# Base value of the expert-phase progress semaphores in the raw Bass attention and MoE kernel

A Trainium2 kernel in raw Bass, reviewed for correctness before it was run.

## The reference

~~~python
import numpy as np
import jax
import jax.numpy as jnp
def _softmax(x, axis=-1):
    return jax.nn.softmax(x, axis=axis)
def _gelu(x):
    return jax.nn.gelu(x, approximate=True)
def _silu(x):
    return jax.nn.silu(x)
def _sigmoid(x):
    return jax.nn.sigmoid(x)
def _layernorm(x, axis=-1, eps=1e-05):
    m = jnp.mean(x, axis=axis, keepdims=True)
    v = jnp.var(x, axis=axis, keepdims=True)
    return (x - m) / jnp.sqrt(v + eps)
def _scatter_add(tgt, idx, src, axis=0):
    return tgt.at[idx].add(src)
def _segment_sum(src, seg, n):
    return jax.ops.segment_sum(src, seg, n)
kernel_name = 'mk_seq_preln_d1_jaxref_r8_290538'
def setup_inputs(seed: int=0):
    np.random.seed(seed)
    _w = jnp.asarray
    def _L0_attn_setup():
        import jax, jax.numpy as jnp
        import numpy as np
        NUM_HEADS = 16
        EPS = 1e-06
        def _split_heads(t, h):
            b, s, d = t.shape
            return t.reshape(b, s, h, d // h).transpose(0, 2, 1, 3)
        key = jax.random.key(seed)
        ks = jax.random.split(key, 6)
        b, s, d = (4, 512, 128)
        scale = 1.0 / np.sqrt(d)
        return {'x': jax.random.normal(ks[0], (b, s, d), dtype=jnp.float32), 'wq': jax.random.normal(ks[1], (d, d), dtype=jnp.float32) * scale, 'wk': jax.random.normal(ks[2], (d, d), dtype=jnp.float32) * scale, 'wv': jax.random.normal(ks[3], (d, d), dtype=jnp.float32) * scale, 'wo': jax.random.normal(ks[4], (d, d), dtype=jnp.float32) * scale, 'bo': jnp.zeros((d,), dtype=jnp.float32)}
    _L0_attn_in = _L0_attn_setup()
    def _L0_ffn_setup():
        import jax, jax.numpy as jnp
        import numpy as np
        S, B, H, F, E, K = (256, 2, 128, 256, 8, 2)
        def _moe_forward(hidden_states, router_w, w1, b1, w2, b2):
            s, b, h = hidden_states.shape
            T = s * b
            x = hidden_states.reshape(T, h)
            logits = jnp.einsum('th,eh->te', x, router_w)
            topk_logits, topk_idx = jax.lax.top_k(logits, K)
            probs = jax.nn.softmax(topk_logits, axis=-1)
            combine = jnp.zeros((T, E), dtype=x.dtype)
            combine = combine.at[jnp.arange(T)[:, None], topk_idx].add(probs.astype(x.dtype))
            hmid = jnp.einsum('th,efh->etf', x, w1) + b1[:, None, :]
            hmid = jax.nn.gelu(hmid, approximate=False)
            y = jnp.einsum('etf,ehf->eth', hmid, w2) + b2[:, None, :]
            out = jnp.einsum('eth,te->th', y, combine)
            return out.reshape(s, b, h)
        key = jax.random.key(seed)
        ks = jax.random.split(key, 6)
        std = 0.02
        return {'hidden_states': jax.random.normal(ks[0], (S, B, H), dtype=jnp.float32), 'router_w': jax.random.normal(ks[1], (E, H), dtype=jnp.float32) * std, 'w1': jax.random.normal(ks[2], (E, F, H), dtype=jnp.float32) * (1.0 / np.sqrt(H)), 'b1': jnp.zeros((E, F), dtype=jnp.float32), 'w2': jax.random.normal(ks[3], (E, H, F), dtype=jnp.float32) * (1.0 / np.sqrt(F)), 'b2': jnp.zeros((E, H), dtype=jnp.float32)}
    _L0_ffn_in = _L0_ffn_setup()
    _d = {'L0_attn_x': _L0_attn_in['x'], 'L0_attn_wq': _L0_attn_in['wq'], 'L0_attn_wk': _L0_attn_in['wk'], 'L0_attn_wv': _L0_attn_in['wv'], 'L0_attn_wo': _L0_attn_in['wo'], 'L0_attn_bo': _L0_attn_in['bo'], 'L0_ffn_router_w': _L0_ffn_in['router_w'], 'L0_ffn_w1': _L0_ffn_in['w1'], 'L0_ffn_b1': _L0_ffn_in['b1'], 'L0_ffn_w2': _L0_ffn_in['w2'], 'L0_ffn_b2': _L0_ffn_in['b2']}
    _x0 = _d['L0_attn_x']
    _d['L0_attn_x'] = jax.random.normal(jax.random.fold_in(jax.random.key(seed), 1), (4, 1024, 128), dtype=_x0.dtype)
    del _x0
    return _d
def reference(L0_attn_x, L0_attn_wq, L0_attn_wk, L0_attn_wv, L0_attn_wo, L0_attn_bo, L0_ffn_router_w, L0_ffn_w1, L0_ffn_b1, L0_ffn_w2, L0_ffn_b2):
    def _L0_attn_ref(x, wq, wk, wv, wo, bo):
        import jax, jax.numpy as jnp
        import numpy as np
        NUM_HEADS = 16
        EPS = 1e-06
        def _split_heads(t, h):
            b, s, d = t.shape
            return t.reshape(b, s, h, d // h).transpose(0, 2, 1, 3)
        h = NUM_HEADS
        q = _split_heads(x @ wq.T, h)
        k = _split_heads(x @ wk.T, h)
        v = _split_heads(x @ wv.T, h)
        qf = jax.nn.elu(q) + 1.0
        kf = jax.nn.elu(k) + 1.0
        k_sum = jnp.sum(kf, axis=-2)
        denom = jnp.sum(qf * k_sum[:, :, None, :], axis=-1, keepdims=True) + EPS
        kv = jnp.einsum('bhsd,bhse->bhde', kf, v)
        q_kv = jnp.einsum('bhsd,bhde->bhse', qf, kv)
        out = q_kv / denom
        b, _, s, dh = out.shape
        out = out.transpose(0, 2, 1, 3).reshape(b, s, h * dh)
        return out @ wo.T + bo
    def _L0_ffn_ref(hidden_states, router_w, w1, b1, w2, b2):
        import jax, jax.numpy as jnp
        import numpy as np
        S, B, H, F, E, K = (256, 2, 128, 256, 8, 2)
        def _moe_forward(hidden_states, router_w, w1, b1, w2, b2):
            s, b, h = hidden_states.shape
            T = s * b
            x = hidden_states.reshape(T, h)
            logits = jnp.einsum('th,eh->te', x, router_w)
            topk_logits, topk_idx = jax.lax.top_k(logits, K)
            probs = jax.nn.softmax(topk_logits, axis=-1)
            combine = jnp.zeros((T, E), dtype=x.dtype)
            combine = combine.at[jnp.arange(T)[:, None], topk_idx].add(probs.astype(x.dtype))
            hmid = jnp.einsum('th,efh->etf', x, w1) + b1[:, None, :]
            hmid = jax.nn.gelu(hmid, approximate=False)
            y = jnp.einsum('etf,ehf->eth', hmid, w2) + b2[:, None, :]
            out = jnp.einsum('eth,te->th', y, combine)
            return out.reshape(s, b, h)
        return _moe_forward(hidden_states, router_w, w1, b1, w2, b2)
    x = L0_attn_x
    x = x + _L0_attn_ref(_layernorm(x, axis=-1), L0_attn_wq, L0_attn_wk, L0_attn_wv, L0_attn_wo, L0_attn_bo)
    x = x + _L0_ffn_ref(_layernorm(x, axis=-1), L0_ffn_router_w, L0_ffn_w1, L0_ffn_b1, L0_ffn_w2, L0_ffn_b2)
    return x
_drawn_inputs = setup_inputs
def setup_inputs(seed=0):
    import zlib
    import numpy as np
    out = dict(_drawn_inputs(seed))
    spreads = {'L0_attn_bo': (0.0, 0.1), 'L0_ffn_b1': (0.0, 0.1), 'L0_ffn_b2': (0.0, 0.1)}
    factors = {}
    for name, (base, spread) in spreads.items():
        noise = np.random.default_rng([zlib.crc32(name.encode()), seed]).standard_normal(out[name].shape)
        drawn = base * np.exp(spread * noise) if base else spread * noise
        out[name] = jnp.asarray(drawn.astype(out[name].dtype))
    for name, factor in factors.items():
        out[name] = (out[name] * factor).astype(out[name].dtype)
    return out
~~~

## The kernel before

This version passed the check below.

~~~python
from contextlib import ExitStack
import concourse.bass as bass
from concourse import mybir
P = 128
F32 = mybir.dt.float32
F32R = mybir.dt.float32r
ALU = mybir.AluOpType
ACT = mybir.ActivationFunctionType
AX_X = mybir.AxisListType.X
ds = bass.ds
LN_EPS = 1e-5
DEN_EPS = 1e-6
BELOW_ALL = -3.0e38
def attention_moe_program(nc, x, wqT, wkvT, woT, bo, routerT, w1T, b1T, w2T, b2T, out):
    B, S, D = x.shape
    E = routerT.shape[1]
    F = w1T.shape[1] // E
    FC = F // P
    TPB = S // P
    HALF = TPB // 2
    NH = 16
    DH = D // NH
    HW = HALF * P
    assert D == P and HW == 512 and TPB * E <= P
    with ExitStack() as ctx:
        def sb(name, shape, dt=F32):
            return ctx.enter_context(nc.sbuf_tensor(name, shape, dt))
        def ps(name, shape):
            return ctx.enter_context(nc.psum_tensor(name, shape, F32))
        def sem(name):
            return ctx.enter_context(nc.semaphore(name))
        wq_sb = sb("wq_sb", [P, D])
        wkv_sb = sb("wkv_sb", [P, 2, D])
        wo_sb = sb("wo_sb", [P, D])
        bo_sb = sb("bo_sb", [P, D])
        router_sb = sb("router_sb", [P, E])
        w1_sb = sb("w1_sb", [P, E * F])
        w1_hi = sb("w1_hi", [P, E * F], F32R)
        w1_lo = sb("w1_lo", [P, E * F], F32R)
        b1_sb = sb("b1_sb", [P, E * FC])
        w2_sb = sb("w2_sb", [P, E * FC, D])
        b2_sb = sb("b2_sb", [P, E])
        ident = sb("ident", [P, P])
        head_mask = sb("head_mask", [P, P])
        head_cols = sb("head_cols", [P, NH])
        rank = sb("rank", [P, TPB, E])
        minus_half = sb("minus_half", [P, TPB])
        x_sb = sb("x_sb", [P, B * TPB * D])
        ln1_parts = sb("ln1_parts", [P, TPB, 6])
        ln1_mv = sb("ln1_mv", [P, TPB, 2])
        ln1_ve = sb("ln1_ve", [P, TPB])
        ln1_rstd = sb("ln1_rstd", [P, TPB])
        xn1 = sb("xn1", [P, TPB, D])
        xn1T = sb("xn1T", [P, 2, HW])
        exp_q = sb("exp_q", [P, 2, HW])
        qfT = sb("qfT", [P, 2, HW])
        exp_k = sb("exp_k", [P, 2, HW])
        kf = sb("kf", [P, TPB, D])
        v_ones = sb("v_ones", [P, TPB, D + 4])
        kv_heads = sb("kv_heads", [P, D])
        ksum_heads = sb("ksum_heads", [P, NH])
        den = sb("den", [P, TPB * NH])
        rden = sb("rden", [P, TPB, NH])
        att = sb("att", [P, TPB, D])
        attT = sb("attT", [P, 2, HW])
        ln2_parts = sb("ln2_parts", [P, TPB, 6])
        ln2_mv = sb("ln2_mv", [P, TPB, 2])
        ln2_ve = sb("ln2_ve", [P, TPB])
        ln2_rstd = sb("ln2_rstd", [P, TPB])
        xn2 = sb("xn2", [P, TPB, D])
        xn2T = sb("xn2T", [P, TPB * P])
        xn2_hi = sb("xn2_hi", [P, B * TPB * P], F32R)
        xn2_lo = sb("xn2_lo", [P, B * TPB * P], F32R)
        logits = sb("logits", [P, TPB, E])
        rt_a = sb("rt_a", [P, TPB, E])
        rt_b = sb("rt_b", [P, TPB, E])
        first = sb("first", [P, TPB, E])
        second = sb("second", [P, TPB, E])
        top1 = sb("top1", [P, TPB])
        top2 = sb("top2", [P, TPB])
        best = sb("best", [P, TPB])
        gap = sb("gap", [P, TPB])
        tanh_gap = sb("tanh_gap", [P, TPB])
        prob1 = sb("prob1", [P, TPB])
        prob2 = sb("prob2", [P, TPB])
        combine = sb("combine", [P, TPB, E])
        combineT = sb("combineT", [TPB * E, P])
        combine_all = sb("combine_all", [P, 2, E, HW])
        hidden = sb("hidden", [P, 2, FC, HW])
        scaled = sb("scaled", [P, 2, HW])
        acc = sb("acc", [P, 2, HW])
        combine_dram = nc.dram_tensor("combine_dram", [B * TPB * E, P], F32, kind="Internal").ap()
        work = [ps("work0", [P, 512]), ps("work1", [P, 512])]
        kv_ps = ps("kv_ps", [P, 512])
        h_ps = [[ps(f"h_ps{s}{c}", [P, 512]) for c in range(FC)] for s in range(2)]
        y_ps = ps("y_ps", [P, 512])
        den_ps = kv_ps[:, 256:256 + TPB * NH]
        logit_ps = kv_ps[:, 384:384 + TPB * E]
        combT_ps = kv_ps[0:TPB * E, 0:P]
        NAMES = """w_attn w_moe x_in consts zeros
            split passed
            ln1_parts_done ln1_mv_done ln1_ve_done ln1_rstd_done xn1_done xn1T_ps xn1T_done bo_added
            q_ps exp_q_done exp_q_min qf_done k_ps exp_k_done exp_k_min kf_done v_ps v_done
            kv_sum kv_done num_ps den_done rden_done att_done attT_ps attT_done x1_ps x1_done
            ln2_parts_done ln2_mv_done ln2_ve_done ln2_rstd_done xn2_done xn2T_ps xn2_hi_done xn2T_done xn2_lo_done
            logit_done route gap_done tanh_done combine_done combT_done combT_copied comb_stored comb_in0 comb_in1
            h_done gelu_done y_done scaled_done acc_done outT_done out_done out_stored""".split()
        s = {n: sem(n) for n in NAMES}
        def wait_apart(eng, name, value):
            eng.wait_ge(s[name], value)
            eng.sem_inc(s["passed"], 1)
        def token_cols(b, j, n):
            return ds((b * TPB + j) * P, n * P)
        x_dram = x.rearrange("b (p j) d -> b p (j d)", j=TPB)
        out_dram = out.rearrange("b (p j) d -> b p (j d)", j=TPB)
        def load_x(sp, b):
            if isinstance(b, int):
                src = x_dram[b]
            else:
                src = x_dram[ds(b, 1)].rearrange("o p n -> (o p) n")
            sp.dma_start(x_sb[:, token_cols(b, 0, TPB)], src).then_inc(s["x_in"], 16)
        def spread_combine(sp, b, half):
            src = combine_dram[ds(b * (TPB * E) + half * HALF * E, HALF * E), :]
            src = src.rearrange("(j e) p -> e j p", e=E)
            for e in range(E):
                sp.dma_start(combine_all[:, half, e, :].rearrange("q (j p) -> q j p", p=P),
                             src[e:e + 1].broadcast_to([P, HALF, P])).then_inc(s[f"comb_in{half}"], 16)
        def store_out(sp, b, half):
            sp.wait_ge(s["out_done"], b * 2 + half + 1)
            if isinstance(b, int):
                dst = out_dram[b][:, half * HALF * D:(half + 1) * HALF * D]
            else:
                dst = out_dram[ds(b, 1)].rearrange("o p n -> (o p) n")[:, half * HALF * D:(half + 1) * HALF * D]
            sp.dma_start(dst, x_sb[:, token_cols(b, half * HALF, HALF)]).then_inc(s["out_stored"], 16)
        def store_combine(sp, b):
            sp.wait_ge(s["combT_copied"], b + 1)
            sp.dma_start(combine_dram[ds(b * (TPB * E), TPB * E), :], combineT[:, :]).then_inc(s["comb_stored"], 16)
            sp.wait_ge(s["comb_stored"], b * 16 + 16)
        def dve_ln_stats(dve, b, which):
            src_cols = x_sb
            parts, mv = (ln1_parts, ln1_mv) if which == 1 else (ln2_parts, ln2_mv)
            for j in range(TPB):
                last = nc.vector.bn_stats(parts[:, j, :], src_cols[:, token_cols(b, j, 1)])
            last.then_inc(s[f"ln{which}_parts_done"], 1)
            wait_apart(dve, f"ln{which}_parts_done", b + 1)
            for j in range(TPB):
                last = nc.vector.bn_aggr(mv[:, j, :], parts[:, j, :])
            last.then_inc(s[f"ln{which}_mv_done"], 1)
        def pool_rstd(pool, b, which):
            mv, ve, rstd = (ln1_mv, ln1_ve, ln1_rstd) if which == 1 else (ln2_mv, ln2_ve, ln2_rstd)
            wait_apart(pool, f"ln{which}_mv_done", b + 1)
            nc.gpsimd.tensor_scalar(ve[:, :], mv[:, :, 1], LN_EPS, None, ALU.add).then_inc(s[f"ln{which}_ve_done"], 1)
            pool.wait_ge(s[f"ln{which}_ve_done"], b + 1)
            nc.gpsimd.tensor_tensor(rstd[:, :], ve[:, :], minus_half[:, :], ALU.pow).then_inc(s[f"ln{which}_rstd_done"], 1)
        def dve_ln_apply(dve, b, which):
            mv, rstd, xn, done = (ln1_mv, ln1_rstd, xn1, "xn1_done") if which == 1 else (ln2_mv, ln2_rstd, xn2, "xn2_done")
            dve.wait_ge(s[f"ln{which}_rstd_done"], b + 1)
            for j in range(TPB):
                last = nc.vector.tensor_scalar(xn[:, j, :], x_sb[:, token_cols(b, j, 1)], mv[:, j, 0:1], rstd[:, j:j + 1],
                                               ALU.subtract, ALU.mult)
                if j % HALF == HALF - 1:
                    last.then_inc(s[done], 1)
        def pe_transpose_half(dst, src, half):
            for j in range(HALF):
                last = nc.tensor.transpose(dst[:, j * P:(j + 1) * P], src[:, half * HALF + j, :], ident[:, :])
            return last
        class Pe:
            def __init__(self, pe, b):
                self.pe, self.b = pe, b
            def norm1_transposed(self, h):
                pe, b = self.pe, self.b
                pe.wait_ge(s["xn1_done"], b * 2 + h + 1)
                if not isinstance(b, int) or b > 0:
                    pe.wait_ge(s["xn2_lo_done"], b * 2 - 1 + h)
                    pe.wait_ge(s["xn2T_done"], b * 2 - 1 + h)
                pe_transpose_half(work[h], xn1, h).then_inc(s["xn1T_ps"], 1)
            def queries(self, h):
                pe, b = self.pe, self.b
                pe.wait_ge(s["xn1T_done"], b * 2 + h + 1)
                nc.tensor.matmul(work[h][:, :], wq_sb[:, :], xn1T[:, h, :], start=True, stop=True).then_inc(s["q_ps"], 1)
            def keys(self, h):
                pe, b = self.pe, self.b
                pe.wait_ge(s["qf_done"], b * 2 + h + 1)
                for j in range(HALF):
                    last = nc.tensor.matmul(work[h][:, j * P:(j + 1) * P], xn1T[:, h, j * P:(j + 1) * P], wkv_sb[:, 0, :],
                                            start=True, stop=True)
                last.then_inc(s["k_ps"], 1)
            def values(self, h):
                pe, b = self.pe, self.b
                pe.wait_ge(s["kf_done"], b * 2 + h + 1)
                for j in range(HALF):
                    last = nc.tensor.matmul(work[h][:, j * P:(j + 1) * P], xn1T[:, h, j * P:(j + 1) * P], wkv_sb[:, 1, :],
                                            start=True, stop=True)
                last.then_inc(s["v_ps"], 1)
            def kv_sums(self):
                pe, b = self.pe, self.b
                pe.wait_ge(s["v_done"], b * 2 + 2)
                if not isinstance(b, int) or b > 0:
                    pe.wait_ge(s["combT_copied"], b)
                for j in range(TPB):
                    last = nc.tensor.matmul(kv_ps[:, 0:D + 1], kf[:, j, :], v_ones[:, j, 0:D + 1],
                                            start=(j == 0), stop=(j == TPB - 1))
                last.then_inc(s["kv_sum"], 1)
            def numerators(self, h):
                pe, b = self.pe, self.b
                pe.wait_ge(s["kv_done"], b + 1)
                for j in range(HALF):
                    t = h * HALF + j
                    q = qfT[:, h, j * P:(j + 1) * P]
                    nc.tensor.matmul(den_ps[:, t * NH:(t + 1) * NH], q, ksum_heads[:, :], start=True, stop=True)
                    last = nc.tensor.matmul(work[h][:, j * P:(j + 1) * P], q, kv_heads[:, :], start=True, stop=True)
                last.then_inc(s["num_ps"], 1)
            def att_transposed(self, h):
                pe, b = self.pe, self.b
                pe.wait_ge(s["att_done"], b * 2 + h + 1)
                pe_transpose_half(work[h], att, h).then_inc(s["attT_ps"], 1)
            def out_projection(self, h):
                pe, b = self.pe, self.b
                pe.wait_ge(s["attT_done"], b * 2 + h + 1)
                for j in range(HALF):
                    last = nc.tensor.matmul(work[h][:, j * P:(j + 1) * P], attT[:, h, j * P:(j + 1) * P], wo_sb[:, :],
                                            start=True, stop=True)
                last.then_inc(s["x1_ps"], 1)
            def norm2_transposed(self, h):
                pe, b = self.pe, self.b
                pe.wait_ge(s["xn2_done"], b * 2 + h + 1)
                pe_transpose_half(work[h], xn2, h).then_inc(s["xn2T_ps"], 1)
            def router(self):
                pe, b = self.pe, self.b
                pe.wait_ge(s["xn2T_done"], b * 2 + 2)
                for t in range(TPB):
                    last = nc.tensor.matmul(logit_ps[:, t * E:(t + 1) * E], xn2T[:, t * P:(t + 1) * P], router_sb[:, :],
                                            start=True, stop=True)
                last.then_inc(s["logit_done"], 1)
            def combine_transposed(self):
                pe, b = self.pe, self.b
                wait_apart(pe, "combine_done", b + 1)
                nc.tensor.transpose(combT_ps, combine[:, :, :].rearrange("p j e -> p (j e)"), ident[:, :])\
                    .then_inc(s["combT_done"], 1)
        class Act:
            def __init__(self, act, b):
                self.act, self.b = act, b
            def norm1_copy(self, h):
                self.act.wait_ge(s["xn1T_ps"], self.b * 2 + h + 1)
                nc.scalar.activation(xn1T[:, h, :], work[h][:, :], ACT.Copy).then_inc(s["xn1T_done"], 1)
            def exp_queries(self, h):
                self.act.wait_ge(s["q_ps"], self.b * 2 + h + 1)
                nc.scalar.activation(exp_q[:, h, :], work[h][:, :], ACT.Exp).then_inc(s["exp_q_done"], 1)
            def exp_keys(self, h):
                self.act.wait_ge(s["k_ps"], self.b * 2 + h + 1)
                nc.scalar.activation(exp_k[:, h, :], work[h][:, :], ACT.Exp).then_inc(s["exp_k_done"], 1)
            def values_copy(self, h):
                self.act.wait_ge(s["v_ps"], self.b * 2 + h + 1)
                nc.scalar.activation(v_ones[:, h * HALF:(h + 1) * HALF, 0:D],
                                     work[h][:, :].rearrange("p (j d) -> p j d", d=D), ACT.Copy).then_inc(s["v_done"], 1)
            def att_copy(self, h):
                self.act.wait_ge(s["attT_ps"], self.b * 2 + h + 1)
                nc.scalar.activation(attT[:, h, :], work[h][:, :], ACT.Copy).then_inc(s["attT_done"], 1)
            def norm2_copies(self, h):
                self.act.wait_ge(s["xn2T_ps"], self.b * 2 + h + 1)
                nc.scalar.activation(xn2_hi[:, token_cols(self.b, h * HALF, HALF)], work[h][:, :], ACT.Copy)\
                    .then_inc(s["xn2_hi_done"], 1)
                nc.scalar.activation(xn2T[:, h * HW:(h + 1) * HW], work[h][:, :], ACT.Copy).then_inc(s["xn2T_done"], 1)
            def tanh(self):
                self.act.wait_ge(s["gap_done"], self.b + 1)
                nc.scalar.activation(tanh_gap[:, :], gap[:, :], ACT.Tanh, scale=0.5).then_inc(s["tanh_done"], 1)
            def combine_copy(self):
                self.act.wait_ge(s["combT_done"], self.b + 1)
                if not isinstance(self.b, int) or self.b > 0:
                    self.act.wait_ge(s["comb_stored"], self.b * 16)
                nc.scalar.activation(combineT[:, :], combT_ps, ACT.Copy).then_inc(s["combT_copied"], 1)
        def pool_clamp(pool, b, which, h):
            buf = exp_q if which == "q" else exp_k
            wait_apart(pool, f"exp_{which}_done", b * 2 + h + 1)
            nc.gpsimd.tensor_scalar(buf[:, h, :], buf[:, h, :], 1.0, None, ALU.min).then_inc(s[f"exp_{which}_min"], 1)
        def pool_add_bo(pool, b):
            pool.wait_ge(s["xn1_done"], b * 2 + 2)
            for j in range(TPB):
                cols = x_sb[:, token_cols(b, j, 1)]
                last = nc.gpsimd.tensor_tensor(cols, cols, bo_sb[:, :], ALU.add)
            last.then_inc(s["bo_added"], 1)
        def dve_features(dve, b, which, h):
            buf, dst, done = (exp_q, qfT[:, h, :], "qf_done") if which == "q" else (exp_k, kf[:, h * HALF:(h + 1) * HALF, :], "kf_done")
            dve.wait_ge(s[f"exp_{which}_min"], b * 2 + h + 1)
            src, e = work[h][:, :], buf[:, h, :]
            if which == "k":
                dst = dst.rearrange("p j d -> p (j d)")
            nc.vector.scalar_tensor_tensor(dst, src, 0.0, e, ALU.max, ALU.add).then_inc(s[done], 1)
        def dve_kv(dve, b):
            dve.wait_ge(s["kv_sum"], b + 1)
            nc.vector.tensor_tensor(kv_heads[:, :], kv_ps[:, 0:D], head_mask[:, :], ALU.mult)
            nc.vector.tensor_scalar(ksum_heads[:, :], head_cols[:, :], kv_ps[:, D:D + 1], None, ALU.mult).then_inc(s["kv_done"], 1)
        def dve_den(dve, b):
            dve.wait_ge(s["num_ps"], b * 2 + 2)
            nc.vector.tensor_scalar(den[:, :], den_ps, DEN_EPS, None, ALU.add).then_inc(s["den_done"], 1)
            dve.wait_ge(s["den_done"], b + 1)
            nc.vector.reciprocal(rden[:, :, :].rearrange("p j n -> p (j n)"), den[:, :]).then_inc(s["rden_done"], 1)
            dve.wait_ge(s["rden_done"], b + 1)
        def dve_att(dve, b, h):
            r = rden[:, h * HALF:(h + 1) * HALF, :].rearrange("p j n -> p (j n)").unsqueeze(2).broadcast_to([P, HALF * NH, DH])
            nc.vector.tensor_tensor(att[:, h * HALF:(h + 1) * HALF, :].rearrange("p j (n e) -> p (j n) e", e=DH),
                                    work[h][:, :].rearrange("p (m e) -> p m e", e=DH), r, ALU.mult).then_inc(s["att_done"], 1)
        def dve_x1(dve, b, h):
            dve.wait_ge(s["x1_ps"], b * 2 + h + 1)
            if h == 0:
                dve.wait_ge(s["bo_added"], b + 1)
            cols = x_sb[:, token_cols(b, h * HALF, HALF)]
            nc.vector.tensor_tensor(cols, work[h][:, :], cols, ALU.add).then_inc(s["x1_done"], 1)
        def dve_norm2_lo(dve, b, h):
            cols = token_cols(b, h * HALF, HALF)
            dve.wait_ge(s["xn2T_done"], b * 2 + h + 1)
            nc.vector.tensor_tensor(xn2_lo[:, cols], work[h][:, :], xn2_hi[:, cols].bitcast(F32), ALU.subtract)\
                .then_inc(s["xn2_lo_done"], 1)
        ROUTE = 14
        def dve_route(dve, b):
            count = [0]
            def landed(ins):
                count[0] += 1
                ins.then_inc(s["route"], 1)
                dve.wait_ge(s["route"], b * ROUTE + count[0])
            def over_experts(a):
                return a[:, :].unsqueeze(2).broadcast_to([P, TPB, E])
            V = nc.vector
            dve.wait_ge(s["logit_done"], b + 1)
            landed(V.tensor_copy(logits[:, :, :].rearrange("p j e -> p (j e)"), logit_ps))
            def choose(values, top, chosen):
                landed(V.reduce_max(top[:, :], values[:, :, :], AX_X))
                landed(V.tensor_tensor(rt_a[:, :, :], values[:, :, :], over_experts(top), ALU.is_equal))
                landed(V.tensor_tensor(rt_a[:, :, :], rt_a[:, :, :], rank[:, :, :], ALU.mult))
                landed(V.reduce_max(best[:, :], rt_a[:, :, :], AX_X))
                landed(V.tensor_tensor(chosen[:, :, :], rt_a[:, :, :], over_experts(best), ALU.is_equal))
            choose(logits, top1, first)
            landed(V.scalar_tensor_tensor(rt_b[:, :, :], first[:, :, :], BELOW_ALL, logits[:, :, :], ALU.mult, ALU.add))
            choose(rt_b, top2, second)
            V.tensor_tensor(gap[:, :], top1[:, :], top2[:, :], ALU.subtract).then_inc(s["gap_done"], 1)
            dve.wait_ge(s["tanh_done"], b + 1)
            V.tensor_scalar(prob1[:, :], tanh_gap[:, :], 0.5, 0.5, ALU.mult, ALU.add)
            landed(V.tensor_scalar(prob2[:, :], tanh_gap[:, :], -0.5, 0.5, ALU.mult, ALU.add))
            V.tensor_tensor(first[:, :, :], first[:, :, :], over_experts(prob1), ALU.mult)
            landed(V.tensor_tensor(second[:, :, :], second[:, :, :], over_experts(prob2), ALU.mult))
            V.tensor_tensor(combine[:, :, :], first[:, :, :], second[:, :, :], ALU.add).then_inc(s["combine_done"], 1)
            assert count[0] == ROUTE
        def pe_hidden(pe, b, h, e):
            n = (b * 2 + h) * E + e
            if e == 0:
                pe.wait_ge(s["xn2_lo_done"], b * 2 + h + 1)
            if h or e or not isinstance(b, int) or b:
                pe.wait_ge(s["gelu_done"], (n - 1) * FC)
            cols = token_cols(b, h * HALF, HALF)
            for c in range(FC):
                w = slice((e * FC + c) * P, (e * FC + c + 1) * P)
                dst = h_ps[e % 2][c][:, :]
                nc.tensor.matmul(dst, w1_hi[:, w], xn2_hi[:, cols], start=True, stop=False)
                nc.tensor.matmul(dst, w1_lo[:, w], xn2_hi[:, cols], start=False, stop=False)
                nc.tensor.matmul(dst, w1_hi[:, w], xn2_lo[:, cols], start=False, stop=True).then_inc(s["h_done"], 1)
        def act_gelu(act, b, h, e):
            n = (b * 2 + h) * E + e
            if h or e or not isinstance(b, int) or b:
                act.wait_ge(s["y_done"], n - 1)
            for c in range(FC):
                act.wait_ge(s["h_done"], n * FC + c + 1)
                i = e * FC + c
                nc.scalar.activation(hidden[:, e % 2, c, :], h_ps[e % 2][c][:, :], ACT.Gelu, bias=b1_sb[:, i:i + 1])\
                    .then_inc(s["gelu_done"], 1)
        def pe_output(pe, b, h, e):
            n = (b * 2 + h) * E + e
            pe.wait_ge(s["scaled_done"], n)
            if h == 1 and e == 1:
                pe.wait_ge(s["out_done"], b * 2 + 1)
            if h == 0 and e == 0:
                pe.wait_ge(s["out_done"], b * 2)
            for c in range(FC):
                pe.wait_ge(s["gelu_done"], n * FC + c + 1)
                last = nc.tensor.matmul(y_ps[:, :], w2_sb[:, e * FC + c, :], hidden[:, e % 2, c, :],
                                        start=(c == 0), stop=(c == FC - 1))
            last.then_inc(s["y_done"], 1)
        def dve_scale(dve, b, h, e):
            n = (b * 2 + h) * E + e
            dve.wait_ge(s["y_done"], n + 1)
            if e == 0:
                dve.wait_ge(s[f"comb_in{h}"], (b + 1) * E * 16)
            if e in (1, 2) and (h > 0 or not isinstance(b, int) or b > 0):
                dve.wait_ge(s["acc_done"], (b * 2 + h) * (E - 1))
            if e > 2:
                dve.wait_ge(s["acc_done"], (b * 2 + h) * (E - 1) + e - 2)
            dst = acc[:, h, :] if e == 0 else scaled[:, e % 2, :]
            nc.vector.scalar_tensor_tensor(dst, y_ps[:, :], b2_sb[:, e:e + 1], combine_all[:, h, e, :], ALU.add, ALU.mult)\
                .then_inc(s["scaled_done"], 1)
        def pool_sum(pool, b, h, e):
            if e == 0:
                return
            pool.wait_ge(s["scaled_done"], (b * 2 + h) * E + e + 1)
            if e > 1:
                pool.wait_ge(s["acc_done"], (b * 2 + h) * (E - 1) + e - 1)
            nc.gpsimd.tensor_tensor(acc[:, h, :], acc[:, h, :], scaled[:, e % 2, :], ALU.add).then_inc(s["acc_done"], 1)
        def pe_out_transposed(pe, b, h):
            pe.wait_ge(s["acc_done"], (b * 2 + h + 1) * (E - 1))
            pe.wait_ge(s["scaled_done"], (b * 2 + h + 1) * E + 1 - h)
            for j in range(HALF):
                last = nc.tensor.transpose(y_ps[:, j * P:(j + 1) * P], acc[:, h, j * P:(j + 1) * P], ident[:, :])
            last.then_inc(s["outT_done"], 1)
        def dve_out(dve, b, h):
            dve.wait_ge(s["outT_done"], b * 2 + h + 1)
            cols = x_sb[:, token_cols(b, h * HALF, HALF)]
            nc.vector.tensor_tensor(cols, y_ps[:, :], cols, ALU.add).then_inc(s["out_done"], 1)
        block = ctx.enter_context(nc.Block())
        @block.sync
        def _(sp):
            load_x(sp, 0)
            for dst, src in ((wq_sb[:, :], wqT), (wkv_sb[:, :, :].rearrange("p a d -> p (a d)"), wkvT), (wo_sb[:, :], woT),
                             (bo_sb[:, :], bo.rearrange("(o d) -> o d", o=1).broadcast_to([P, D])), (router_sb[:, :], routerT)):
                sp.dma_start(dst, src).then_inc(s["w_attn"], 16)
            sp.dma_start(w1_sb[:, :], w1T).then_inc(s["w_moe"], 16)
            for dst, src in ((b1_sb[:, :], b1T), (w2_sb[:, :, :].rearrange("p a d -> p (a d)"), w2T), (b2_sb[:, :], b2T)):
                sp.dma_start(dst, src).then_inc(s["w_moe"], 16)
            sp.wait_ge(s["x_in"], 16)
            load_x(sp, 1)
            store_combine(sp, 0)
            spread_combine(sp, 0, 0)
            spread_combine(sp, 0, 1)
            with sp.Fori(1, B - 1) as b:
                sp.wait_ge(s["x_in"], b * 16 + 16)
                load_x(sp, b + 1)
                store_combine(sp, b)
                for half in range(2):
                    sp.wait_ge(s["scaled_done"], ((b - 1) * 2 + half + 1) * E)
                    spread_combine(sp, b, half)
                    store_out(sp, b - 1, half)
            store_combine(sp, B - 1)
            for half in range(2):
                sp.wait_ge(s["scaled_done"], ((B - 2) * 2 + half + 1) * E)
                spread_combine(sp, B - 1, half)
                store_out(sp, B - 2, half)
            for half in range(2):
                store_out(sp, B - 1, half)
            sp.wait_ge(s["out_stored"], 2 * B * 16)
        @block.gpsimd
        def _(pool):
            g = nc.gpsimd
            g.memset(ident[:, :], 0.0)
            g.memset(head_mask[:, :], 1.0)
            g.memset(head_cols[:, :], 1.0)
            g.memset(minus_half[:, :], -0.5)
            for e in range(E):
                g.memset(rank[:, :, e], float(E - e))
            g.memset(v_ones[:, :, D:D + 1], 1.0).then_inc(s["zeros"], 1)
            pool.wait_ge(s["zeros"], 1)
            g.affine_select(out=ident[:, :], in_=ident[:, :], compare_op=ALU.not_equal, fill=1.0, base=0,
                            pattern=[[-1, P]], channel_multiplier=1)
            m = head_mask[:, :].rearrange("p (n e) -> p n e", e=DH)
            g.affine_select(out=m, in_=m, compare_op=ALU.is_ge, fill=0.0, base=0,
                            pattern=[[-DH, NH], [0, DH]], channel_multiplier=1)
            g.affine_select(out=head_cols[:, :], in_=head_cols[:, :], compare_op=ALU.is_ge, fill=0.0, base=0,
                            pattern=[[-DH, NH]], channel_multiplier=1).then_inc(s["zeros"], 1)
            pool.wait_ge(s["zeros"], 2)
            g.affine_select(out=m, in_=m, compare_op=ALU.is_ge, fill=0.0, base=DH - 1,
                            pattern=[[DH, NH], [0, DH]], channel_multiplier=-1)
            g.affine_select(out=head_cols[:, :], in_=head_cols[:, :], compare_op=ALU.is_ge, fill=0.0, base=DH - 1,
                            pattern=[[DH, NH]], channel_multiplier=-1).then_inc(s["consts"], 1)
            def experts(b_moe, b_att):
                for i in range(2 * E):
                    if b_att is not None:
                        if i == 0:
                            pool_rstd(pool, b_att, 1)
                        if i == 2:
                            pool_clamp(pool, b_att, "q", 0)
                            pool_clamp(pool, b_att, "q", 1)
                        if i == 4:
                            pool_clamp(pool, b_att, "k", 0)
                            pool_clamp(pool, b_att, "k", 1)
                        if i == 6:
                            pool_add_bo(pool, b_att)
                        if i == 9:
                            pool_rstd(pool, b_att, 2)
                    pool_sum(pool, b_moe, *divmod(i, E))
            pool.wait_ge(s["w_attn"], 80)
            pool_rstd(pool, 0, 1)
            for which in "qk":
                pool_clamp(pool, 0, which, 0)
                pool_clamp(pool, 0, which, 1)
            pool_add_bo(pool, 0)
            pool_rstd(pool, 0, 2)
            with pool.Fori(1, B) as b:
                experts(b - 1, b)
            experts(B - 1, None)
        @block.scalar
        def _(act):
            act.wait_ge(s["w_moe"], 64)
            nc.scalar.activation(w1_hi[:, :], w1_sb[:, :], ACT.Copy).then_inc(s["split"], 1)
            def experts(b_moe, b_att, more):
                a = Act(act, b_att)
                for i in range(2 * E):
                    if i + 1 < 2 * E:
                        act_gelu(act, b_moe, *divmod(i + 1, E))
                    elif more:
                        act_gelu(act, b_moe + 1, 0, 0)
                    if b_att is None:
                        continue
                    for h in range(2):
                        if i == 1:
                            a.norm1_copy(h)
                        if i == 2:
                            a.exp_queries(h)
                        if i == 4:
                            a.exp_keys(h)
                        if i == 5:
                            a.values_copy(h)
                        if i == 8:
                            a.att_copy(h)
                        if i == 10:
                            a.norm2_copies(h)
                    if i == 12:
                        a.tanh()
                    if i == 13:
                        a.combine_copy()
            a = Act(act, 0)
            for step in (a.norm1_copy, a.exp_queries, a.exp_keys, a.values_copy, a.att_copy, a.norm2_copies):
                step(0)
                step(1)
            a.tanh()
            a.combine_copy()
            act_gelu(act, 0, 0, 0)
            with act.Fori(1, B) as b:
                experts(b - 1, b, True)
            experts(B - 1, None, False)
        @block.vector
        def _(dve):
            def norm2_stats(b):
                wait_apart(dve, "x1_done", b * 2 + 2)
                dve_ln_stats(dve, b, 2)
            def experts(b_moe, b_att):
                for i in range(2 * E):
                    h, e = divmod(i, E)
                    dve_scale(dve, b_moe, h, e)
                    if h == 1 and e == 0:
                        dve_out(dve, b_moe, 0)
                    if b_att is None:
                        continue
                    if i == 0:
                        wait_apart(dve, "x_in", b_att * 16 + 16)
                        dve_ln_stats(dve, b_att, 1)
                        dve_ln_apply(dve, b_att, 1)
                    if i == 3:
                        dve_features(dve, b_att, "q", 0)
                        dve_features(dve, b_att, "q", 1)
                    if i == 4:
                        dve_features(dve, b_att, "k", 0)
                        dve_features(dve, b_att, "k", 1)
                    if i == 6:
                        dve_kv(dve, b_att)
                    if i == 7:
                        dve_den(dve, b_att)
                        dve_att(dve, b_att, 0)
                        dve_att(dve, b_att, 1)
                    if i == 8:
                        dve_x1(dve, b_att, 0)
                        dve_x1(dve, b_att, 1)
                    if i == 9:
                        norm2_stats(b_att)
                        dve_ln_apply(dve, b_att, 2)
                    if i == 10:
                        dve_norm2_lo(dve, b_att, 0)
                        dve_norm2_lo(dve, b_att, 1)
                    if i == 11:
                        dve_route(dve, b_att)
                dve_out(dve, b_moe, 1)
            dve.wait_ge(s["consts"], 1)
            dve.wait_ge(s["x_in"], 16)
            dve_ln_stats(dve, 0, 1)
            dve_ln_apply(dve, 0, 1)
            dve.wait_ge(s["split"], 1)
            nc.vector.tensor_tensor(w1_lo[:, :], w1_sb[:, :], w1_hi[:, :].bitcast(F32), ALU.subtract).then_inc(s["split"], 1)
            for which in "qk":
                dve_features(dve, 0, which, 0)
                dve_features(dve, 0, which, 1)
            dve_kv(dve, 0)
            dve_den(dve, 0)
            dve_att(dve, 0, 0)
            dve_att(dve, 0, 1)
            dve_x1(dve, 0, 0)
            dve_x1(dve, 0, 1)
            norm2_stats(0)
            dve_ln_apply(dve, 0, 2)
            dve_norm2_lo(dve, 0, 0)
            dve_norm2_lo(dve, 0, 1)
            dve_route(dve, 0)
            with dve.Fori(1, B) as b:
                experts(b - 1, b)
            experts(B - 1, None)
        @block.tensor
        def _(pe):
            def experts(b_moe, b_att, more):
                a = Pe(pe, b_att)
                for i in range(2 * E):
                    h, e = divmod(i, E)
                    if i + 1 < 2 * E:
                        pe_hidden(pe, b_moe, *divmod(i + 1, E))
                    elif more:
                        pe_hidden(pe, b_moe + 1, 0, 0)
                    if b_att is not None:
                        for g in range(2):
                            if i == 4:
                                a.keys(g)
                            if i == 7:
                                a.numerators(g)
                            if i == 8:
                                a.att_transposed(g)
                        if i == 13:
                            a.combine_transposed()
                    pe_output(pe, b_moe, h, e)
                    if h == 1 and e == 0:
                        pe_out_transposed(pe, b_moe, 0)
                    if b_att is not None:
                        for g in range(2):
                            if i == 1:
                                a.norm1_transposed(g)
                            if i == 2:
                                a.queries(g)
                            if i == 5:
                                a.values(g)
                            if i == 8:
                                a.out_projection(g)
                            if i == 10:
                                a.norm2_transposed(g)
                        if i == 6:
                            a.kv_sums()
                        if i == 11:
                            a.router()
                pe_out_transposed(pe, b_moe, 1)
            pe.wait_ge(s["consts"], 1)
            pe.wait_ge(s["w_attn"], 80)
            a = Pe(pe, 0)
            for step in (a.norm1_transposed, a.queries, a.keys, a.values):
                step(0)
                step(1)
            a.kv_sums()
            for step in (a.numerators, a.att_transposed, a.out_projection, a.norm2_transposed):
                step(0)
                step(1)
            a.router()
            a.combine_transposed()
            pe.wait_ge(s["w_moe"], 64)
            pe.wait_ge(s["split"], 2)
            pe_hidden(pe, 0, 0, 0)
            with pe.Fori(1, B) as b:
                experts(b - 1, b, True)
            experts(B - 1, None, False)
def kernel(L0_attn_x, L0_attn_wq, L0_attn_wk, L0_attn_wv, L0_attn_wo, L0_attn_bo,
           L0_ffn_router_w, L0_ffn_w1, L0_ffn_b1, L0_ffn_w2, L0_ffn_b2):
    import numpy as np
    import concourse.bacc as bacc
    from concourse.bass_utils import run_bass_kernel_spmd
    def c(a):
        return np.ascontiguousarray(a)
    x = np.asarray(L0_attn_x)
    E, F, D = L0_ffn_w1.shape
    FC = F // P
    arrays = {
        "x": c(x),
        "wqT": c(np.asarray(L0_attn_wq).T),
        "wkvT": c(np.concatenate([np.asarray(L0_attn_wk).T, np.asarray(L0_attn_wv).T], axis=1)),
        "woT": c(np.asarray(L0_attn_wo).T),
        "bo": c(L0_attn_bo),
        "routerT": c(np.asarray(L0_ffn_router_w).T),
        "w1T": c(np.asarray(L0_ffn_w1).transpose(2, 0, 1).reshape(D, E * F)),
        "b1T": c(np.asarray(L0_ffn_b1).reshape(E, FC, P).transpose(2, 0, 1).reshape(P, E * FC)),
        "w2T": c(np.asarray(L0_ffn_w2).reshape(E, D, FC, P).transpose(3, 0, 2, 1).reshape(P, E * FC * D)),
        "b2T": c(np.asarray(L0_ffn_b2).T),
    }
    nc = bacc.Bacc("TRN2", target_bir_lowering=False, num_devices=1)
    args = [nc.dram_tensor(f"in_{n}", a.shape, mybir.dt.from_np(a.dtype), kind="ExternalInput").ap()
            for n, a in arrays.items()]
    out = nc.dram_tensor("out", x.shape, F32, kind="ExternalOutput").ap()
    attention_moe_program(nc, *args, out)
    r = run_bass_kernel_spmd(nc, [{f"in_{n}": a for n, a in arrays.items()}], core_ids=[0])
    return r.results[0]["out"]
~~~

## The change

The five semaphores that pace the expert pipeline (`gelu_done`, `y_done`, `scaled_done`, `acc_done`, `out_done`) now count from one instead of zero. The engine that produces each count raises it once with `sem_inc` at the head of its program. Every wait on those names goes through a helper, `counted`, which adds the same one to the threshold. "Nothing done yet" thus becomes a real wait for 1 rather than a wait for 0, and the schedule stays as it was.

~~~diff
--- before.py
+++ after.py
@@ -105,8 +105,11 @@
             ln2_parts_done ln2_mv_done ln2_ve_done ln2_rstd_done xn2_done xn2T_ps xn2_hi_done xn2T_done xn2_lo_done
             logit_done route gap_done tanh_done combine_done combT_done combT_copied comb_stored comb_in0 comb_in1
             h_done gelu_done y_done scaled_done acc_done outT_done out_done out_stored""".split()
         s = {n: sem(n) for n in NAMES}
+        FROM_ONE = ("gelu_done", "y_done", "scaled_done", "acc_done", "out_done")
+        def counted(eng, name, n):
+            eng.wait_ge(s[name], n + 1)
         def wait_apart(eng, name, value):
             eng.wait_ge(s[name], value)
             eng.sem_inc(s["passed"], 1)
         def token_cols(b, j, n):
@@ -125,9 +128,9 @@
             for e in range(E):
                 sp.dma_start(combine_all[:, half, e, :].rearrange("q (j p) -> q j p", p=P),
                              src[e:e + 1].broadcast_to([P, HALF, P])).then_inc(s[f"comb_in{half}"], 16)
         def store_out(sp, b, half):
-            sp.wait_ge(s["out_done"], b * 2 + half + 1)
+            counted(sp, "out_done", b * 2 + half + 1)
             if isinstance(b, int):
                 dst = out_dram[b][:, half * HALF * D:(half + 1) * HALF * D]
             else:
                 dst = out_dram[ds(b, 1)].rearrange("o p n -> (o p) n")[:, half * HALF * D:(half + 1) * HALF * D]
@@ -344,9 +347,9 @@
             n = (b * 2 + h) * E + e
             if e == 0:
                 pe.wait_ge(s["xn2_lo_done"], b * 2 + h + 1)
             if h or e or not isinstance(b, int) or b:
-                pe.wait_ge(s["gelu_done"], (n - 1) * FC)
+                counted(pe, "gelu_done", (n - 1) * FC)
             cols = token_cols(b, h * HALF, HALF)
             for c in range(FC):
                 w = slice((e * FC + c) * P, (e * FC + c + 1) * P)
                 dst = h_ps[e % 2][c][:, :]
@@ -355,48 +358,48 @@
                 nc.tensor.matmul(dst, w1_hi[:, w], xn2_lo[:, cols], start=False, stop=True).then_inc(s["h_done"], 1)
         def act_gelu(act, b, h, e):
             n = (b * 2 + h) * E + e
             if h or e or not isinstance(b, int) or b:
-                act.wait_ge(s["y_done"], n - 1)
+                counted(act, "y_done", n - 1)
             for c in range(FC):
                 act.wait_ge(s["h_done"], n * FC + c + 1)
                 i = e * FC + c
                 nc.scalar.activation(hidden[:, e % 2, c, :], h_ps[e % 2][c][:, :], ACT.Gelu, bias=b1_sb[:, i:i + 1])\
                     .then_inc(s["gelu_done"], 1)
         def pe_output(pe, b, h, e):
             n = (b * 2 + h) * E + e
-            pe.wait_ge(s["scaled_done"], n)
+            counted(pe, "scaled_done", n)
             if h == 1 and e == 1:
-                pe.wait_ge(s["out_done"], b * 2 + 1)
+                counted(pe, "out_done", b * 2 + 1)
             if h == 0 and e == 0:
-                pe.wait_ge(s["out_done"], b * 2)
+                counted(pe, "out_done", b * 2)
             for c in range(FC):
-                pe.wait_ge(s["gelu_done"], n * FC + c + 1)
+                counted(pe, "gelu_done", n * FC + c + 1)
                 last = nc.tensor.matmul(y_ps[:, :], w2_sb[:, e * FC + c, :], hidden[:, e % 2, c, :],
                                         start=(c == 0), stop=(c == FC - 1))
             last.then_inc(s["y_done"], 1)
         def dve_scale(dve, b, h, e):
             n = (b * 2 + h) * E + e
-            dve.wait_ge(s["y_done"], n + 1)
+            counted(dve, "y_done", n + 1)
             if e == 0:
                 dve.wait_ge(s[f"comb_in{h}"], (b + 1) * E * 16)
             if e in (1, 2) and (h > 0 or not isinstance(b, int) or b > 0):
-                dve.wait_ge(s["acc_done"], (b * 2 + h) * (E - 1))
+                counted(dve, "acc_done", (b * 2 + h) * (E - 1))
             if e > 2:
-                dve.wait_ge(s["acc_done"], (b * 2 + h) * (E - 1) + e - 2)
+                counted(dve, "acc_done", (b * 2 + h) * (E - 1) + e - 2)
             dst = acc[:, h, :] if e == 0 else scaled[:, e % 2, :]
             nc.vector.scalar_tensor_tensor(dst, y_ps[:, :], b2_sb[:, e:e + 1], combine_all[:, h, e, :], ALU.add, ALU.mult)\
                 .then_inc(s["scaled_done"], 1)
         def pool_sum(pool, b, h, e):
             if e == 0:
                 return
-            pool.wait_ge(s["scaled_done"], (b * 2 + h) * E + e + 1)
+            counted(pool, "scaled_done", (b * 2 + h) * E + e + 1)
             if e > 1:
-                pool.wait_ge(s["acc_done"], (b * 2 + h) * (E - 1) + e - 1)
+                counted(pool, "acc_done", (b * 2 + h) * (E - 1) + e - 1)
             nc.gpsimd.tensor_tensor(acc[:, h, :], acc[:, h, :], scaled[:, e % 2, :], ALU.add).then_inc(s["acc_done"], 1)
         def pe_out_transposed(pe, b, h):
-            pe.wait_ge(s["acc_done"], (b * 2 + h + 1) * (E - 1))
-            pe.wait_ge(s["scaled_done"], (b * 2 + h + 1) * E + 1 - h)
+            counted(pe, "acc_done", (b * 2 + h + 1) * (E - 1))
+            counted(pe, "scaled_done", (b * 2 + h + 1) * E + 1 - h)
             for j in range(HALF):
                 last = nc.tensor.transpose(y_ps[:, j * P:(j + 1) * P], acc[:, h, j * P:(j + 1) * P], ident[:, :])
             last.then_inc(s["outT_done"], 1)
         def dve_out(dve, b, h):
@@ -422,22 +425,23 @@
                 sp.wait_ge(s["x_in"], b * 16 + 16)
                 load_x(sp, b + 1)
                 store_combine(sp, b)
                 for half in range(2):
-                    sp.wait_ge(s["scaled_done"], ((b - 1) * 2 + half + 1) * E)
+                    counted(sp, "scaled_done", ((b - 1) * 2 + half + 1) * E)
                     spread_combine(sp, b, half)
                     store_out(sp, b - 1, half)
             store_combine(sp, B - 1)
             for half in range(2):
-                sp.wait_ge(s["scaled_done"], ((B - 2) * 2 + half + 1) * E)
+                counted(sp, "scaled_done", ((B - 2) * 2 + half + 1) * E)
                 spread_combine(sp, B - 1, half)
                 store_out(sp, B - 2, half)
             for half in range(2):
                 store_out(sp, B - 1, half)
             sp.wait_ge(s["out_stored"], 2 * B * 16)
         @block.gpsimd
         def _(pool):
             g = nc.gpsimd
+            pool.sem_inc(s["acc_done"], 1)
             g.memset(ident[:, :], 0.0)
             g.memset(head_mask[:, :], 1.0)
             g.memset(head_cols[:, :], 1.0)
             g.memset(minus_half[:, :], -0.5)
@@ -484,8 +488,9 @@
                 experts(b - 1, b)
             experts(B - 1, None)
         @block.scalar
         def _(act):
+            act.sem_inc(s["gelu_done"], 1)
             act.wait_ge(s["w_moe"], 64)
             nc.scalar.activation(w1_hi[:, :], w1_sb[:, :], ACT.Copy).then_inc(s["split"], 1)
             def experts(b_moe, b_att, more):
                 a = Act(act, b_att)
@@ -563,8 +568,10 @@
                         dve_norm2_lo(dve, b_att, 1)
                     if i == 11:
                         dve_route(dve, b_att)
                 dve_out(dve, b_moe, 1)
+            dve.sem_inc(s["scaled_done"], 1)
+            dve.sem_inc(s["out_done"], 1)
             dve.wait_ge(s["consts"], 1)
             dve.wait_ge(s["x_in"], 16)
             dve_ln_stats(dve, 0, 1)
             dve_ln_apply(dve, 0, 1)
@@ -626,8 +633,9 @@
                             a.kv_sums()
                         if i == 11:
                             a.router()
                 pe_out_transposed(pe, b_moe, 1)
+            pe.sem_inc(s["y_done"], 1)
             pe.wait_ge(s["consts"], 1)
             pe.wait_ge(s["w_attn"], 80)
             a = Pe(pe, 0)
             for step in (a.norm1_transposed, a.queries, a.keys, a.values):
~~~

## The check

The check is the build for the chip, then a run in the instruction-level simulator with its race detector on. The run must end, and the outputs must be finite and agree with the reference within bounds. The ways it can end:

A. it passes
B. a data race: two accesses to the same memory (SBUF, PSUM or DRAM) that nothing orders, a PSUM bank conflict among them
C. a semaphore race: a wait that different increments can meet, or an increment or clear that is not ordered with a wait and can change what the wait sees
D. deadlock or hang: instructions wait on each other for ever, whether the build finds the cycle, the simulator stops, or the run times out
E. NaN or inf turns up in an output or on the way
F. wrong values: finite, but they differ from the reference by more than the check allows
G. a read of memory that was never written or still holds another tile's data, or an access out of bounds
H. the build refuses the kernel: no space, an operand or instruction that the hardware rules do not allow, or a check of the builder such as low-precision accumulation
I. the chip stops the program with an error

## The review, before the run

The change touches no operand, shape, bank or instruction order. What can break is the arithmetic of five semaphores: a wait left on the old base, a base increment that is missing or doubled, one that comes too late, or one that can be confused with a real increment.

**Waits, name by name.** A wait left at the old threshold would pass one step early and expose a buffer, unless another wait already gives the order.
- `gelu_done` is waited on in `pe_hidden` (`(n - 1) * FC`) and `pe_output` (`n * FC + c + 1`). Both use `counted`.
- `y_done` is waited on in `act_gelu` (`n - 1`) and `dve_scale` (`n + 1`). Both are converted.
- `scaled_done` is waited on in `pe_output`, `pool_sum`, `pe_out_transposed` and twice on the sync engine, inside and after its `Fori`. All five are converted.
- `acc_done` is waited on twice in `dve_scale`, in `pool_sum` and in `pe_out_transposed`. All are converted.
- `out_done` is waited on in `store_out` and twice in `pe_output`. All are converted.
- Names built at run time (`s[done]`, `s[f"exp_{which}_min"]`, `wait_apart`) reach only `xn*`, `qf`, `kf`, `exp_*`, `ln*`, `x1_done`, `x_in` and `combine_done`. `outT_done` and `h_done` keep base zero and raw waits. No wait is shifted without its base.

**Base increments.** Each is issued once, outside every `Fori`, by the engine that makes the real increments: `act` for `gelu_done`, `pe` for `y_done`, `dve` for `scaled_done` and `out_done`, `pool` for `acc_done`. Only one engine feeds each semaphore. The base is first in program order, ahead of any instruction carrying that semaphore's `then_inc`. The Trainium skill's PSUM page warns that an increment on a trailing sequencer instruction may fire before earlier engine work completes. Here the increment leads and vouches for no work, so the hazard does not arise. A value of n + 1 still means exactly n completions.

**Totals with B=4, E=8, FC=2.** `gelu_done` ends at 128 + 1, and its largest wait, n = 63, c = 1, is 128 + 1. `y_done` and `scaled_done` end at 64 + 1, with last waits of 64 + 1. `acc_done` ends at 56 + 1, with a last wait of 56 + 1. `out_done` ends at 8 + 1, with a last `store_out` wait of 8 + 1. All are reached. `comb_in*` already climbs to 512, so range is no concern.

**Deadlock.** Former waits for 0 now need 1: `pe_hidden` and `act_gelu` at n = 1, `pe_output` at n = 0 on `scaled_done` and `out_done`. Each needed `sem_inc` precedes every wait on its engine, so it depends on nothing. Even if a builder pass merged it into the next wait or instruction (`w_moe`, `consts`, the first `memset`), those depend only on input loads and constant setup. No cycle forms.

**Buffers the counts protect.** The thresholds mean the same completions as before:
- `h_ps[e % 2]` is rewritten after GELU n − 2.
- `hidden[:, e % 2]` is rewritten after output n − 2.
- `y_ps` is rewritten after the previous scale, or after `dve_out` where a transpose sat in the bank.
- `scaled[:, e % 2]` is rewritten after the addition two experts back.
- `acc[:, h]` is rewritten one batch later. The DVE has by then passed `outT_done` for that half.
- `combine_all` halves are refilled after eight scales.

**Loop expressions.** In the `Fori` bodies the threshold gains a constant, as in `b * 2 + half + 1 + 1`. Waits such as `b * 16 + 16` already had this form. `FROM_ONE` is unused and harmless.

**Unchanged and safe:** the float32r split, PSUM start flags, masks, routing, layouts and numerics.

**Least trusted place:** a semaphore fed by both a bare `sem_inc` and instruction completions, for example `act.sem_inc(s["gelu_done"], 1)` followed by the `activation` increments. A strict detector might call the two sources unordered. They come from one instruction stream with the bare one first, so no wait has two possible explanations.

Chances: A 91%, B 2%, C 3%, D 2%, E 0.3%, F 0.5%, G 0.2%, H 0.8%, I 0.2%.

Forecast: A

## The result

The version passed the check.

## Which parts matter

Each of these was run through the same check:

- the change without its part at lines 367 to 385 (from `pe.wait_ge(s["scaled_done"], n)`) of the kernel before: failed with a data race ("RaceCondition: Single-core race (core 0) / WRITE(hidden) without proper synchronization with prior op READ(hidden) which is PE instruction #96, but this WRITE is only synchronized with PE instructions through #86. / Prior Instruction I-1689 :  PE Matmult wait:S[gelu_done]>=R[PE_tmp_1667] out=[dt.float32@y_ps_set:[[512, 128], [1, 512]]] in=[dt.float32@hidden_set:[[2048, 128], [1, 512]], dt.float32@w2_sb_set:[[2048, 128], [1, 128]]] start_tensor_calc=True stop_tensor_calc=False tile_size=(128, 128) tile_position=(0, 0) ")
- the change without its part at lines 392 to 426 (from `pool.wait_ge(s["scaled_done"], (b * 2 + h) * E + e + 1)`) of the kernel before: read memory that it had not written, or went out of bounds ("RuntimeError: Attempt to read data for sbuf tensor scaled (id: 64) accessed memory that's uninitialized")
- the change without its part at lines 488 to 630 (from `act.wait_ge(s["w_moe"], 64)`) of the kernel before: deadlocked ("DeadlockException: Deadlock detected! / simulate(): machine quiescent with 5 timeline(s) still parked — deadlock: /   core 0 I-1690: parked on SemWait { wait: SyncWait { sync_type: semaphore, id: 157, ant_name: Some("scaled_done"), wait_mode: sem_ge_reg, wait_value: None, wait_reg: Some("PE_tmp_1686") }, receive_overhead_ns: 12 }")

## Why

**Why it holds.** Five semaphores gained a base of one, and every wait on them gained the same one through `eng.wait_ge(s[name], n + 1)`. A threshold n + 1 therefore still means n completions. Each base is a single `sem_inc` outside every loop, issued by the engine that makes the real increments and ahead of them in its stream. It depends on nothing. Three runs with a part left out show both halves are needed.

**Waits of `pe_output` and `dve_scale` left raw (lines 367 to 385).** `counted(pe, "gelu_done", n * FC + c + 1)` is what holds the matmul back until GELU has filled `hidden[:, e % 2, c, :]`. Raw, with n = 0 and c = 0, the wait asks for 1, and the base alone meets it.

The two numbers in the race message fit that place if only matmuls and transposes are counted. Before the loop the PE issues 8 + 2 + 8 + 8 + 8 + 16 + 8 + 8 + 8 + 8 + 1 = 83. Then `pe_hidden(pe, 0, 0, 0)` issues 84 to 89, and the third of them, #86, carries the first `h_done`. In the first trip `pe_hidden` for expert 1 issues 90 to 95, so #96 is the first matmul of `pe_output` for expert 0. The message gives it `start_tensor_calc=True stop_tensor_calc=False`, as c = 0 requires. The write synchronized only through #86 is then the GELU of expert 0, chunk 0, whose wait is `h_done` ≥ 1. Nothing ordered it with the read.

**Waits from `pool_sum` to the sync loop left raw (lines 392 to 426).** For e = 1 the raw threshold is 0·8 + 1 + 1 = 2. The base plus the scale of expert 0 meets it, yet expert 0 writes `acc`, not `scaled`. In that trip the vector engine still has layer norm work between its scales of experts 0 and 1. GpSimd therefore reads `scaled[:, 1, :]` before anything has written it. The run stopped on exactly that tensor.

**Base increments of ACT, DVE and PE left out (lines 488 to 630).** In code order, the PE's loop body issues `pe_hidden` for expert 1, which passes because two GELUs make `gelu_done` 2 against a wait for 1. It then reaches `pe_output` for n = 0, which waits for `scaled_done` ≥ 1. On the vector engine the first instruction of the body that could raise it is `dve_scale` for n = 0. That stands behind `counted(dve, "y_done", n + 1)`, a wait for 2. In this run only `pe_output` raises `y_done`, and its increment comes after the parked wait.

So PE waits for DVE and DVE waits for PE. ACT needs `y_done` ≥ 1 for expert 1, GpSimd needs `ln1_mv_done`, and sync needs `combT_copied`. That accounts for the five parked timelines. In the full change the base of `scaled_done` satisfies that PE wait at once.

**Not run.** No run leaves out only the `acc_done` base on GpSimd, or only the conversions in `store_out`, `pe_hidden`, `act_gelu` or the sync engine's wait after its loop. By the code, a raw wait there would pass one step early, and a missing `acc_done` base would leave every wait on that name one short.

The evidence also does not show why the first run reported a race on `hidden` rather than an unwritten read. Nor does it show which of the waits within each part would have failed alone.

## On a chip

A simulator pass does not show how the five engines overlap at real speed; the Trainium skill's PSUM page says two engines touching one bank and quadrant at once raise an error, so the thresholds guarding `h_ps` and `y_ps` carry the same weight on a chip. That a leading `sem_inc` is harmless there rests on the code, since it vouches for no work; no chip run is shown.

## The review in hindsight

The forecast was right. The deciding step was listing every wait on each of the five names, matching it to `counted`, and checking the base increments separately: "No wait is shifted without its base."

Both halves were confirmed. "A wait left at the old threshold would pass one step early and expose a buffer" is what the first two runs show, on `hidden` and on `scaled`. The deadlock paragraph named "`pe_output` at n = 0 on `scaled_done`" as a wait that now depends on the base, and the third run parked a PE wait on that semaphore.

The place it trusted least, a bare `sem_inc` mixed with completion increments on one semaphore, raised no complaint from the detector. The argument given, one stream with the bare increment first, is consistent with that.

The totals in the review agree with the code, but two lists are incomplete. The former waits for 0 also include `dve_scale` at e = 1 and e = 2 on `acc_done` in the first loop trip, because `b` is not an `int` there; GpSimd's leading `sem_inc` meets them, so the conclusion stands. The names built at run time also include `comb_in{h}`, which keeps its base of zero and its raw wait.

## What to carry to other kernels

When a semaphore's base value moves, list every wait on that name across all engines and every initial increment. A wait left on the old base can pass one step early, which the runs here reported as a race and as an unwritten read; a missing base can leave a first-trip wait that nothing can meet. Work out the first trip with numbers, because a threshold that used to be 0 becomes a real wait, and one of 1 left raw is met by the base alone. The Trainium skill's PSUM page warns that a trailing sequencer increment does not signal completed engine work; a base increment is free of that because it stands for no work, and here it also comes before every real increment.
